# A change to a kernel

A Trainium2 kernel in raw Bass. Each change is traced through the code before it is run; then its result is given, and at the end why.

## The inputs

The reference program's inputs, by name, type and shape:

~~~text
L0_attn_a_hidden_states: float32 [16, 1024, 256]
L0_attn_a_Wq: float32 [256, 256]
L0_attn_a_Wk: float32 [256, 256]
L0_attn_a_Wv: float32 [256, 256]
L0_attn_a_Wb: float32 [256, 4]
L0_attn_a_conv_q_w: float32 [256, 4]
L0_attn_a_conv_k_w: float32 [256, 4]
L0_attn_a_conv_v_w: float32 [256, 4]
L0_attn_a_local_w: float32 [256, 7]
L0_attn_a_mid_w: float32 [256, 25]
L0_attn_a_r_w1: float32 [312, 624]
L0_attn_a_r_b1: float32 [624]
L0_attn_a_r_w2: float32 [624, 16]
L0_attn_a_r_b2: float32 [16]
L0_attn_a_mix_w: float32 [4, 64]
L0_attn_a_onorm_w: float32 [64]
L0_attn_a_Wo: float32 [256, 256]
L0_attn_b_w_qkv: float32 [768, 256]
L0_attn_b_w_out: float32 [256, 256]
L0_ffn_slot_init: float32 [64, 256]
L0_ffn_slot_scale: float32 [64, 1]
L0_ffn_w1: float32 [128, 512]
L0_ffn_b1: float32 [128]
L0_ffn_w2: float32 [64, 128]
L0_ffn_b2: float32 [64]
L0_ffn_gru_wih: float32 [768, 256]
L0_ffn_gru_whh: float32 [768, 256]
L0_ffn_gru_bih: float32 [768]
L0_ffn_gru_bhh: float32 [768]
L0_ffn_wv: float32 [256, 256]
L0_ffn_bv: float32 [256]
L0_ffn_wo: float32 [256, 256]
L0_ffn_bo: float32 [256]
L0_ffn_tau: float32 [1]
~~~

## The kernel

This version passes the check below. Parts that the changes do not touch are left out, as marked.

~~~python
from collections import namedtuple
from contextlib import ExitStack
import numpy as np
import concourse.bass as bass
from concourse import mybir
ALU = mybir.AluOpType
ACT = mybir.ActivationFunctionType
AX = mybir.AxisListType
F32 = mybir.dt.float32
BF16 = mybir.dt.bfloat16
P = 128
SEQS, L, D = 16, 1024, 256
T = L // P
HALVES = D // P
BANK = 512
NB = L // BANK
H, DH = 4, 64
MID, LOCAL = 25, 7
SHIFTS, CG = 4, 32
# ... lines 20 to 22 left out
PATHS = 4
FEATS = 14 * H
HID = 2 * (D + FEATS)
HC = -(-HID // P)
HLAST = HID - (HC - 1) * P
FLOOR = 0.01
EPS = 1e-5
SLOTS, FH, TOPK = 64, 128, 8
# ... lines 31 to 34 left out
CHUNK = 32
BLOCKS = P // CHUNK
def chain_of(eng, sem):
    count = [0]
    def settle(ins):
        count[0] += 1
        ins.then_inc(sem, 1)
        eng.wait_ge(sem, count[0])
# ... lines 43 to 47 left out
def by_blocks(ap, n):
    return ap[:].rearrange("p t (h n) -> p (t h) n", n=n)
def sems(nc, ctx, prefix, names, common=(), lent=()):
    own = {n: lent[i] if lent else ctx.enter_context(nc.semaphore(f"{prefix}_{n}")) for i, n in enumerate(names.split())}
    return named("Semaphores", **own, **{n: x for n, x in zip(COMMON.split(), common)})
def clear(nc, s):
    nums = sorted(x.num for x in s)
    first = nums[0]
    for here, after in zip(nums, nums[1:] + [None]):
        if after != here + 1:
            nc.sync.sem_clear(range(first, here + 1))
            first = after
def setup(nc, w, k, ps, s, ones_rows):
    with ExitStack() as tmp:
        def sb(name, shape, dt=F32):
            return tmp.enter_context(nc.sbuf_tensor(name, shape, dt))
# ... lines 64 to 81 left out
        wv = sb("su_wv", [P, HALVES, D])
# ... lines 83 to 86 left out
        with nc.Block() as block:
            @block.sync
            def _(sp):
                loads = [
# ... lines 91 to 97 left out
                    (onorm, w["onorm"]), (mixw, w["mixw"].rearrange("(k p) -> p k", p=P)),
                    (k.rw1[:, 0:2, :], w["rw1"][0:D].rearrange("(k p) n -> p k n", p=P)),
                    (k.rw1[0:FEATS, 2, :], w["rw1"][D:D + FEATS]),
                    (k.rb1[:, 0:HC - 1], w["rb1"][0:(HC - 1) * P].rearrange("(k p) -> p k", p=P)),
# ... lines 102 to 108 stand in the diff
                    (k.ones2, w["ones2"]),
                    (tau[:, 0:1], w["tau"]), (slot_init, w["slot_init"]), (slot_scale, w["slot_scale"]),
                    (k.w1x, w["w1T"][0:D].rearrange("(k p) n -> p k n", p=P)),
# ... lines 112 to 122 left out
                for dst, src in loads:
                    dst = dst if isinstance(dst, bass.AP) else dst[:]
                    sp.dma_start(dst, src, allow_slow_non_contiguous=True).then_inc(s.loaded, 16)
# ... lines 126 to 131 left out
            def _(pool):
                nc.gpsimd.memset(mean64[:], 1.0 / SLOTS).then_inc(s.const, 1)
                nc.gpsimd.memset(k.mhalf[:], -0.5).then_inc(s.const, 1)
# ... lines 135 to 137 left out
                nc.gpsimd.tensor_tensor(mixv[:, 1, :], mixv[:, 0, :], k.mhalf[:, 0:HALVES], ALU.pow).then_inc(s.mix_square, 1)
                nc.gpsimd.memset(ones[:], 1.0).then_inc(s.const, 1)
            @block.vector
            def _(dve):
                settle = chain_of(dve, s.dve)
                dve.wait_ge(s.all_in, 1)
                nc.vector.tensor_tensor(k.stack[:].rearrange("p n c -> p n c"), bc(taps[:], CG),
                                        eye32[:].unsqueeze(1).to_broadcast([P, (MID_STEPS + LOCAL_STEPS) * GROUPS, CG]),
                                        ALU.mult).then_inc(s.prepared, 1)
# ... lines 147 to 213 left out
        last = nc.vector.bn_stats(k.stats[:, t, :], x[:, t, :])
    settle(last)
    for t in (2 * u, 2 * u + 1):
        last = nc.vector.bn_aggr(k.mv[:, t, :], k.stats[:, t, :])
# ... lines 218 to 227 left out
def normalise_tile(nc, k, x, t):
    return nc.scalar.activation(k.xn[:, t, 0:D], x[:, t, :], ACT.Identity, bias=k.shift[:, t:t + 1],
                                scale=k.rstd[:, t:t + 1])
# ... lines 231 to 234 left out
def add_with_statistics(nc, k, s, dve, settle, out, base=None):
# ... lines 236 to 240 left out
def keep_warm(nc, k, scratch, n):
    for _ in range(n):
        nc.tensor.matmul(scratch, k.identb[:, 0:P], k.identb[:], start=True, stop=True)
# ... lines 244 to 250 left out
def turn_normed_act(nc, k, ps, s, act):
    for n in range(NB):
        act.wait_ge(s.xn_turned, HALVES * n + 1)
        nc.scalar.activation(k.xnT[:, 0, n * BANK:(n + 1) * BANK], ps[:, 4 + HALVES * n, :], ACT.Copy).then_inc(s.xn0, 1)
def turn_normed_dve(nc, k, ps, s, dve):
    for n in range(NB):
        dve.wait_ge(s.xn_turned, HALVES * n + 2)
        nc.vector.tensor_copy(k.xnT[:, 1, n * BANK:(n + 1) * BANK], ps[:, 4 + HALVES * n + 1, :]).then_inc(s.xn1, 1)
def first_norm(nc, k, ps, s, io):
    with nc.Block() as block:
# ... lines 261 to 267 left out
        def _(dve):
            settle = chain_of(dve, s.dve)
            dve.wait_ge(io.loaded, 16)
# ... lines 271 to 277 left out
        def _(pe):
            pe.wait_ge(s.next_normed, T)
            turn_normed_pe(nc, k, ps, s)
# ... lines 281 to 294 stand in the diff
        settle(nc.vector.tensor_tensor(product[:, rows, solved], X[:, j:j + 1, solved].to_broadcast(shape),
                                       block_a[:, rows, j:j + 1].to_broadcast(shape), ALU.mult))
        last = nc.vector.tensor_tensor(X[:, rows, solved], X[:, rows, solved], product[:, rows, solved], ALU.add)
        if j < columns[-1]:
            settle(last)
    return last
def project_and_convolve(nc, k, m, rep, pre, A, TT, bounce, ps, s, lc, io):
# ... lines 302 to 320 stand in the diff
        @block.gpsimd
        def _(pool):
# ... lines 323 to 403 stand in the diff
                    for h in range(H):
                        part = slice(DH * (h % 2), DH * (h % 2) + DH)
                        kt = m.kT[part, h // 2, t * P:(t + 1) * P]
                        col = (2 * j + h // 2) * P
# ... lines 408 to 447 stand in the diff
                    pe.wait_ge((s.rep0, s.rep1)[a], 16 * SHIFTS * (P // CG))
                if u >= 4:
                    pe.wait_ge(lc.evac, u - 3)
                for j in range(steps):
                    for g in range(P // CG):
                        gg = a * (P // CG) + g
                        last = nc.tensor.matmul(
                            ps[CG * g:CG * (g + 1), 4 + u % 4, :], k.stack[:, (base + j) * GROUPS + gg, :],
# ... lines 456 to 540 stand in the diff
            def convolve(i):
                tap, acc = TAPS[i], accs[i]
                for a in range(HALVES):
                    dve.wait_ge(s.tap, HALVES * i + a + 1)
                    src = pre[:, i % 2, a, :]
                    for j in range(1, 4):
                        ins = nc.vector.scalar_tensor_tensor(acc[:, a, :], src[:, j:j + L], k.cw[:, tap, a, j:j + 1],
                                                             acc[:, a, :], ALU.mult, ALU.add)
                        if j < 3:
                            settle(ins)
# ... lines 551 to 566 stand in the diff
                    nc.vector.tensor_tensor(
# ... lines 568 to 586 stand in the diff
            nc.vector.tensor_tensor(m.ev[:].rearrange("p t (h d) -> p (t h) d", h=H),
                                    m.v_tm[:].rearrange("p t (h d) -> p (t h) d", h=H), bc(m.e[:], DH), ALU.mult)
    clear(nc, io)
# ... lines 590 to 592 left out
def delta_rule(nc, k, m, A, TT, ps, s):
    Xd = m.delta_tm[:].rearrange("p t (h n) -> p (t h) n", n=2 * CHUNK)
# ... lines 595 to 598 left out
    with ExitStack() as tmp:
        def sb(name, shape):
            return tmp.enter_context(nc.sbuf_tensor(name, shape, F32))
# ... lines 602 to 605 left out
        S = sb("dr_s", [P, HALVES, P])
# ... lines 607 to 611 left out
        def bank(b, n, first=0):
# ... lines 613 to 617 left out
        def feature_sums(first, src, t, n):
            return nc.vector.tensor_reduce(m.feats[:, t, first * H:(first + n) * H].rearrange("p (n h) -> p n h", h=H),
                                           src.rearrange("p n (h d) -> p n h d", h=H), AX.X, ALU.add)
        at, y6, t6 = bank(AT_T, P), bank(L6, HALF), bank(AT_T, HALF)
        steps = [[step - lag for lag in LAGS] for step in range(T + LAGS[-1])]
        with nc.Block() as block:
            @block.gpsimd
            def _(pool):
                nc.gpsimd.memset(AT5[:], 0.0).then_inc(s.zeroed, 1)
# ... lines 627 to 643 left out
            def _(pe):
                def busy(n, start=False):
                    for _ in range(n):
                        nc.tensor.matmul(ps[:, ST, D:2 * D], k.identb[:, 0:P], k.identb[:, 0:D], start=start, stop=True,
                                         skip_group_check=True)
# ... lines 649 to 855 left out
def route(nc, k, m, ps, s):
    with ExitStack() as tmp:
        def sb(name, shape):
            return tmp.enter_context(nc.sbuf_tensor(name, shape, F32))
# ... lines 860 to 959 left out
def mix_and_project(nc, k, m, ps, s):
    with ExitStack() as tmp:
        def sb(name, shape):
            return tmp.enter_context(nc.sbuf_tensor(name, shape, F32))
        mT = sb("mi_mt", [P, HALVES, L])
        sqT = sb("mi_sqt", [P, HALVES, L])
        oT = sb("mi_ot", [P, HALVES, L])
        ms = sb("mi_ms", [P, T * H])
        scale = sb("mi_scale", [P, T * H])
        wide = sb("mi_wide", [P, T, D])
        paths = [m.local_tm, m.mid_tm, m.delta_tm, m.v_tm]
        TN, GN = T // NB, T * H // NB
        SUMS = 6
        def of(ap, n):
            return ap[:, n * TN:(n + 1) * TN, :].rearrange("p t (h d) -> p (t h) d", h=H)
        def half(n):
            return slice(n * BANK, (n + 1) * BANK)
        with nc.Block() as block:
            @block.gpsimd
            def _(pool):
                for n in range(NB):
                    cols = slice(n * GN, (n + 1) * GN)
# ... lines 982 to 985 left out
            def _(dve):
# ... lines 987 to 992 left out
                for n in range(NB):
                    dve.wait_ge(s.summed, n + 1)
                    nc.vector.tensor_scalar(ms[:, n * GN:(n + 1) * GN], ps[:, SUMS + n, 0:GN], EPS * EPS, None,
                                            ALU.add).then_inc(s.scale_in, 1)
                for n in range(NB):
                    for a in range(HALVES):
                        dve.wait_ge(s.spread, HALVES * n + a + 1)
                        nc.vector.tensor_tensor(oT[:, a, half(n)], mT[:, a, half(n)], ps[:, HALVES * n + a, :],
                                                ALU.mult).then_inc(s.ot, 1)
                add_with_statistics(nc, k, s, dve, settle, lambda u: ps[:, 4 + u, :], base=k.x0)
            @block.scalar
            def _(act):
                for n in range(NB):
                    for a in range(HALVES):
                        act.wait_ge(s.mixed, HALVES * n + a + 1)
                        nc.scalar.activation(sqT[:, a, half(n)], ps[:, HALVES * n + a, :], ACT.Square,
                                             scale=k.mixc[:, a:a + 1]).then_inc(s.square, 1)
                    for a in range(HALVES):
                        nc.scalar.activation(mT[:, a, half(n)], ps[:, HALVES * n + a, :], ACT.Copy).then_inc(s.kept, 1)
                for n in range(NB):
                    act.wait_ge(s.scale, n + 1)
                    nc.scalar.activation(of(wide, n), bc(scale[:, n * GN:(n + 1) * GN], DH), ACT.Copy).then_inc(s.wide, 1)
                normalise(nc, k, s, act, k.x1)
            @block.tensor
            def _(pe):
                def mix(n, some):
                    for i in some:
                        pe.wait_ge(s.part, PATHS * n + i + 1)
                        for a in range(HALVES):
                            for j in range(TN):
                                last = nc.tensor.matmul(ps[:, HALVES * n + a, j * P:(j + 1) * P],
                                                        paths[i][:, n * TN + j, a * P:(a + 1) * P], k.ident[:],
                                                        start=(i == 0 and j == 0), stop=(i == PATHS - 1),
                                                        skip_group_check=True)
                            if i == PATHS - 1:
                                last.then_inc(s.mixed, 1)
                def sum_squares(n):
                    for a in range(HALVES):
                        pe.wait_ge(s.square, HALVES * n + a + 1)
# ... lines 1032 to 1038 stand in the diff
                    pe.wait_ge(s.wide, n + 1)
                    pe.wait_ge(s.kept, HALVES * (n + 1))
                    for a in range(HALVES):
                        for j in range(TN):
# ... lines 1043 to 1046 left out
                def project(n):
                    pe.wait_ge(s.ot, HALVES * (n + 1))
                    for t in range(n * TN, (n + 1) * TN):
                        for a in range(HALVES):
                            last = nc.tensor.matmul(ps[:, 4 + t // 2, (t % 2) * D:(t % 2 + 1) * D], oT[:, a, t * P:(t + 1) * P],
                                                    k.wo[:, a, :], start=(t % 2 == 0 and a == 0), stop=(a == HALVES - 1),
                                                    skip_group_check=True)
                        if t % 2:
                            last.then_inc(s.out, 1)
# ... lines 1056 to 1067 left out
def slot_ffn(nc, k, ps, s, tag, io=None, store=None, load=None):
    with ExitStack() as tmp:
        def sb(name, shape):
            return tmp.enter_context(nc.sbuf_tensor(name, shape, F32))
        hT = sb(f"{tag}_ht", [FH, L])
        lg = sb(f"{tag}_lg", [P, T, SLOTS])
        left = sb(f"{tag}_left", [P, T, SLOTS])
# ... lines 1075 to 1268 left out
RATIO = float(AD) ** -0.5
# ... lines 1270 to 1306 left out
def softmax_attention(nc, k, ps, s, stacked, ones_rows):
    with ExitStack() as tmp:
        def sb(name, shape, dt=F32):
            return tmp.enter_context(nc.sbuf_tensor(name, shape, dt))
# ... lines 1311 to 1516 left out
        with nc.Block() as block:
# ... lines 1518 to 1661 left out
            def _(sp):
                def stack(g, which, cols, done):
                    a, low = g // 2, (g % 2) * GH * AD
                    sp.wait_ge((s.first, s.second, s.third)[which], done)
                    for dst, src, order in ((qs, parts[0], Q_PARTS), (ks, parts[1], K_PARTS)):
                        for c in range(NCOMB):
                            if order[c] == which:
                                sp.dma_start(dst[AD * c:AD * (c + 1), g % NBUF, :, cols],
                                             src[low:low + GH * AD, which, a, cols])\
                                    .then_inc(s.stacked_late if cols.start else stacked[g], 16)
                def rows(h):
                    g, n = h // NB, h % NB
                    sp.wait_ge(s.ring_out, turn_use(h) + 1)
                    sp.dma_start(qs[NCOMB * AD:QROWS, g % NBUF, :, n * BANK:(n + 1) * BANK],
                                 mrow[:, h % 2, :]).then_inc((s.m_rows0, s.m_rows1)[n], 16)
# ... lines 1677 to 1698 left out
COMMON = "dve var rstd xn_turned xn0 xn1"
SET_OF = {"su": 1, "pc": 2, "dr": 1, "ro": 0, "mi": 1, "ff": 0, "sa": 1}
LENT_BY = {"ro": "pc"}
# ... lines 1702 to 1709 stand in the diff
    "mi": "part mixed square kept summed scale_in scale wide spread ot out",
    "ff": "h_ps h logits shifted exp alpha gathered at_ps alphat gi git_ps git gates rz_in rz n_in n mem memt_ps memt "
          "values_ps values out x_out next_normed next_turned next_kept",
    "sa": "const ones first second third rest qk_ps v_ps v_out slot_ready slot_free merged split m_turned m_rows0 m_rows1 scores ring_out "
          "sums o_out osb_turned pool masked stacked_late out turned ot1",
}
def sequence(nc, k, ps, s, stacked, bounce, ones_rows, store, load):
    with ExitStack() as first:
        def sf(name, shape):
            return first.enter_context(nc.sbuf_tensor(name, shape, F32))
        paths = sf("paths", [P, PATHS, T, D])
        m = named(
# ... lines 1722 to 1725 left out
            k_tm=sf("k_tm", [P, T, D]), ev=k.x1,
            beta=sf("beta", [P, T * H]), ss=sf("ss", [P, 2, T * H]),
            rn=sf("rn", [P, 2, T * H]), negd=sf("negd", [P, T * H]), e=sf("e", [P, T * H]),
            prob=sf("prob", [P, T * H, PATHS]))
        with ExitStack() as inner:
            pre = inner.enter_context(nc.sbuf_tensor("pre", [P, 2, HALVES, 3 + L], F32))
            TT = pre[:].rearrange("p i a l -> p (i a l)")[:, 0:T * H * P].rearrange("p (t n) -> p t n", t=T)
            A = inner.enter_context(nc.sbuf_tensor("A", [P, T, H * P], F32))
            with nc.sbuf_tensor("rep", [P, GROUPS, PAD + L], F32) as rep:
# ... lines 1735 to 1741 left out
def build(nc, w, y):
    with ExitStack() as ctx:
        def sb(name, shape, dt=F32):
            return ctx.enter_context(nc.sbuf_tensor(name, shape, dt))
        ps = ctx.enter_context(nc.psum_tensor("ps", [P, 8, BANK], F32))
# ... lines 1747 to 1760 stand in the diff
            bihn=sb("bihn", [SLOTS, D]), wvo=sb("wvo", [P, HALVES, D]), bvo=sb("bvo", [SLOTS, D]),
            wqkvT=sb("wqkvT", [P, HALVES, 3 * D]), woutT=sb("woutT", [P, HALVES, D]),
            mhalf=sb("mhalf", [P, 2 * T * H]),
            x0=sb("x0", [P, T, D]), x1=sb("x1", [P, T, D]), xn=sb("xn", [P, T, D + 1]), xnT=sb("xnT", [P, HALVES, L]),
# ... lines 1765 to 1776 left out
        bounce = nc.dram_tensor("bounce", [3, BLOCKS, T * H, CHUNK, CHUNK], F32, kind="Internal").ap()
        with nc.Block() as block:
            @block.sync
            def _(sp):
                sp.dma_start(k.x0[:], next_x_view[SEQS - 1]).then_inc(s["io"].loaded, 16)
                sp.sem_inc(s["io"].stored, 16 * NB)
# ... lines 1783 to 1785 left out
        with nc.Block() as block:
            @block.sync
            def _(sp):
                sp.wait_ge(s["io"].loaded, 16)
                sp.wait_ge(s["io"].stored, 16 * NB)
def laid_out(inputs):
    def a(name):
        return np.asarray(inputs[name])
    def lags(w, taps, steps):
        padded = np.zeros((D, SHIFTS * steps), w.dtype)
        padded[:, :taps] = w[:, ::-1]
        return padded.reshape(GROUPS, CG, steps, SHIFTS).transpose(3, 1, 2, 0).reshape(P, steps * GROUPS)
# ... lines 1798 to 1810 stand in the diff
        "Wo": a(own + "Wo"), "onorm": np.tile(a(own + "onorm_w"), P // DH)[:, None],
        "mixw": a(own + "mix_w").reshape(-1),
        "rw1": a(own + "r_w1")[feature_rows], "rb1": a(own + "r_b1"), "rw2": np.pad(a(own + "r_w2"), ((0, 0), (0, CG - H * PATHS))),
        "gather": np.tile(np.eye(CG, H * PATHS, dtype=np.float32), (P // CG, 1)), "rb2": rows(a(own + "r_b2"), P),
        "ident": np.eye(P, dtype=np.float32),
        "identb": np.tile(np.eye(P, dtype=np.float32), (1, 4)),
# ... lines 1817 to 1823 stand in the diff
        "bih": rows(a(ffn + "gru_bih"), SLOTS), "bhh": rows(a(ffn + "gru_bhh"), SLOTS),
        "wv": a(ffn + "wv"), "woT": a(ffn + "wo").T,
        "bvb": np.broadcast_to(a(ffn + "bv")[:, None], (D, SLOTS)), "bo": rows(a(ffn + "bo"), SLOTS),
# ... lines 1827 to 1839 left out
~~~

## The check

Each version is built for the chip and then run in the instruction-level simulator with its race detector on. The run must end, and the outputs must be finite and agree with the reference within bounds. A version can fail by a data race, a semaphore race, a deadlock, NaN or inf, wrong values, a read of memory that it has not written, or a refusal by the build. The simulator fills memory that was never written with NaN and refuses most reads of bytes that still belong to an earlier tile.

## Change 1, to the kernel above

~~~diff
--- before.py
+++ after.py
@@ -102,7 +102,7 @@
                     (k.rb1[0:HLAST, HC - 1:HC], w["rb1"][(HC - 1) * P:HID].rearrange("(p k) -> p k", k=1)),
                     (k.rw2[:, 0:HC - 1, :], w["rw2"][0:(HC - 1) * P].rearrange("(k p) n -> p k n", p=P)),
                     (k.rw2[0:HLAST, HC - 1, :], w["rw2"][(HC - 1) * P:HID]),
-                    (k.rb2, w["rb2"]), (k.gather, w["gather"]),
+                    (k.rb2, w["rb2"]), (k.gather, w["gather"]), (k.pick, w["pick"]),
                     (k.ident, w["ident"]), (b_raw[:, 0:4 * P], w["identb"]),
                     (k.incl, w["incl"]),
                     (b_raw[:, 4 * P:5 * P], w["causal"]), (b_raw[:, 5 * P:], w["causalT"]),
@@ -281,14 +281,14 @@
     clear(nc, s)
 def early_features(m):
     return m.prob[:].rearrange("p n c -> p (n c)").rearrange("p (t f h) -> p t f h", t=T, h=H)
-def substitution_tensors(m):
-    def two_squares(ap):
-        flat = ap.rearrange("p t d -> p (t d)").rearrange("p (s i j) -> p s i j", i=CHUNK, j=CHUNK)
-        return flat[:, 0], flat[:, 1]
-    block_a, (X, XT) = two_squares(m.delta_tm)[0], two_squares(m.local_tm)
-    return block_a, XT, X, XT
-def substitute(nc, dve, settle, m, columns):
-    block_a, product, X, _ = substitution_tensors(m)
+def substitution_tensors(m, TT):
+    def two_squares(flat):
+        both = flat.rearrange("p (s i j) -> p s i j", i=CHUNK, j=CHUNK)
+        return both[:, 0], both[:, 1]
+    return (*two_squares(TT.rearrange("p t n -> p (t n)")[:, 0:2 * CHUNK * CHUNK]),
+            *two_squares(m.local_tm.rearrange("p t d -> p (t d)")))
+def substitute(nc, dve, settle, tensors, columns):
+    block_a, product, X, _ = tensors
     for j in columns:
         rows, solved = slice(j + 1, CHUNK), slice(0, j + 1)
         shape = [P, CHUNK - 1 - j, j + 1]
@@ -302,19 +302,30 @@
     def channel_major(ap):
         return ap.rearrange("p t d -> p (t d)").rearrange("p (a l) -> p a l", a=HALVES)
     vT = channel_major(m.delta_tm)
-    accs = [channel_major(m.k_tm[:]), channel_major(m.v_tm), channel_major(m.k_tm[:])]
-    sq = [channel_major(m.local_tm), channel_major(m.mid_tm)]
+    accs = [channel_major(m.k_tm[:]), channel_major(m.v_tm), channel_major(m.mid_tm)]
+    BEHIND = 2 * (3 + L) + 2
+    sq = [channel_major(m.local_tm),
+          pre[:].rearrange("p i a l -> p (i a l)")[:, BEHIND:BEHIND + HALVES * L].rearrange("p (a l) -> p a l", a=HALVES)]
+    rows_of = [k.x1[:, 0:2, :].rearrange("p t d -> p (t d)"), m.mid_tm[:, 0:2, :].rearrange("p t d -> p (t d)")]
     outs = [m.kT, vT, m.qT]
-    AB, SUMS = 6, 7
+    ROWS, PICKED = (7, 0), (6, 1)
     TAPS = (1, 2, 0)
     GRAM = (4, 0, 2, 4)
-    BETA, SS = slice(0, T * H), (slice(2 * T * H, 3 * T * H), slice(4 * T * H, 5 * T * H))
+    NT = BANK // P
+    PICKS = (4 * H, 2 * H)
     Xd = m.delta_tm
-    block_a, product, X, XT = substitution_tensors(m)
+    tensors = substitution_tensors(m, TT)
+    block_a, product, X, XT = tensors
+    scratch = T // 2
+    def picked(i, kind):
+        cols = ps[:, PICKED[i], 0:NT * PICKS[i]].rearrange("p (j n h) -> p n j h", j=NT, h=H)
+        return cols[:, NB * kind:NB * (kind + 1)]
+    def by_halves(ap):
+        return ap.rearrange("p (n j h) -> p n j h", n=NB, h=H)
     def out_cm(a, col, n):
         r, c = 4 * a + col // D, col % D
         return k.xn[:, r:r + n // D, 0:D] if n >= D else k.xn[:, r, c:c + n]
-    units = [(c, a, n) for c in range(2) for a in range(HALVES) for n in range(NB)]
+    units = [(0, a, n) for a in range(HALVES) for n in range(NB)] + [(1, a, n) for n in range(NB) for a in range(HALVES)]
     def rows(b):
         return slice(CHUNK * b, CHUNK * (b + 1))
     with nc.Block() as block:
@@ -323,81 +334,102 @@
             nc.gpsimd.memset(pre[:, :, :, 0:3], 0.0).then_inc(s.padded, 1)
             pool.wait_ge(s.padded, 1)
             nc.gpsimd.memset(rep[:, :, 0:PAD + SHIFTS - 1], 0.0).then_inc(s.padded, 1)
-            X = substitution_tensors(m)[2]
-            pool.wait_ge(s.sums, HALVES)
+            pool.wait_ge(s.rows_ps, 1)
             nc.gpsimd.memset(X, 0.0).then_inc(s.unit, 1)
             pool.wait_ge(s.unit, 1)
             nc.gpsimd.memset(X.rearrange("p i j -> p (i j)")[:, 0:CHUNK * CHUNK:CHUNK + 1], 1.0).then_inc(s.unit, 1)
-            pool.wait_ge(s.conv, 3 * HALVES)
-            nc.gpsimd.memset(TT, 0.0).then_inc(lc.zeroed, 1)
+            pool.wait_ge(s.ss, 1)
+            nc.gpsimd.tensor_tensor(m.rn[:, 0, :], m.ss[:, 0, :], k.mhalf[:, 0:T * H], ALU.pow).then_inc(lc.rnorm, 1)
+            pool.wait_ge(s.turned, T)
+            pool.wait_ge(s.rep0, 16 * SHIFTS * (P // CG))
+            pool.wait_ge(s.rep1, 16 * SHIFTS * (P // CG))
+            nc.gpsimd.memset(Xd[:], 0.0).then_inc(lc.zeroed, 1)
+            pool.wait_ge(s.rows_ps, 2)
+            nc.gpsimd.memset(TT[:, scratch:], 0.0).then_inc(lc.zeroed, 1)
             pool.wait_ge(s.ss, 2)
-            nc.gpsimd.tensor_tensor(m.rn[:], m.ss[:], k.mhalf[:].rearrange("p (i n) -> p i n", i=2),
-                                    ALU.pow).then_inc(lc.rnorm, 1)
+            nc.gpsimd.tensor_tensor(m.rn[:, 1, :], m.ss[:, 1, :], k.mhalf[:, 0:T * H], ALU.pow).then_inc(lc.rnorm, 1)
             pool.wait_ge(lc.inverse, 1)
-            nc.gpsimd.memset(Xd[:], 0.0).then_inc(lc.zeroed, 1)
+            nc.gpsimd.memset(TT[:, 0:scratch], 0.0).then_inc(lc.zeroed, 1)
         @block.sync
         def _(sp):
-            def copies(a):
+            def copies(a, shifts):
                 sp.wait_ge(s.silu, HALVES + a + 1)
-                for sh in range(SHIFTS):
+                for sh in shifts:
                     for g in range(P // CG):
                         sp.dma_start(rep[CG * sh:CG * (sh + 1), a * (P // CG) + g, PAD + sh:PAD + L],
                                      vT[CG * g:CG * (g + 1), a, 0:L - sh]).then_inc((s.rep0, s.rep1)[a], 16)
             sp.wait_ge(s.padded, 2)
-            copies(0)
-            copies(1)
+            copies(0, range(SHIFTS))
             sp.wait_ge(s.a, T)
             for b in range(BLOCKS):
                 part = slice(CHUNK * b, CHUNK * (b + 1))
                 sp.dma_start(bounce[0, b].rearrange("g r c -> r g c"),
                              by_blocks(A, P)[part, :, part]).then_inc(s.blocks_out, 16)
-            sp.wait_ge(s.rep0, 16 * SHIFTS * (P // CG))
+            copies(1, range(SHIFTS // 2))
             sp.wait_ge(s.blocks_out, 16 * BLOCKS)
-            block_a = substitution_tensors(m)[0]
-            sp.wait_ge(s.turned, T)
+            sp.wait_ge(s.conv, 3 * HALVES)
             sp.dma_start(block_a, bounce[0].rearrange("b g r c -> (b g) r c")).then_inc(lc.blocks, 16)
+            copies(1, range(SHIFTS // 2, SHIFTS))
             sp.wait_ge(lc.inverse, 1)
             sp.dma_start(bounce[1].rearrange("b g r c -> (b g) r c"), X).then_inc(lc.inverse_out, 16)
             sp.wait_ge(lc.inverse, 2)
-            sp.dma_start(bounce[2].rearrange("b g r c -> (b g) r c"), XT).then_inc(lc.inverse_out, 16)
-            sp.wait_ge(lc.inverse_out, 32)
-            sp.wait_ge(lc.zeroed, 2)
+            sp.dma_start(bounce[2].rearrange("b g r c -> (b g) r c"), XT).then_inc(lc.turned_out, 16)
+            sp.wait_ge(lc.inverse_out, 16)
+            sp.wait_ge(lc.zeroed, 1)
+            for b in range(BLOCKS - 1):
+                left = CHUNK * (b % 2)
+                sp.dma_start(by_blocks(Xd, 2 * CHUNK)[rows(b), :, left:left + CHUNK],
+                             bounce[1, b].rearrange("g r c -> r g c")).then_inc(lc.inverse_in, 16)
+            sp.wait_ge(lc.turned_out, 16)
+            sp.wait_ge(lc.zeroed, 3)
             for b in range(BLOCKS):
-                if b < 3:
-                    left = CHUNK * (b % 2)
-                    sp.dma_start(by_blocks(Xd, 2 * CHUNK)[rows(b), :, left:left + CHUNK],
-                                 bounce[1, b].rearrange("g r c -> r g c")).then_inc(lc.inverse_in, 16)
                 sp.dma_start(by_blocks(TT, P)[rows(b), :, rows(b)],
                              bounce[2, b].rearrange("g r c -> r g c")).then_inc(lc.inverse_in, 16)
             sp.wait_ge(lc.inverse_in, 16 * (2 * BLOCKS - 1))
         @block.tensor
         def _(pe):
+            def project(i, w, a):
+                for n in range(NB):
+                    u = (i * HALVES + a) * NB + n
+                    if u >= 4:
+                        pe.wait_ge(s.pre, u - 3)
+                    for c in range(HALVES):
+                        last = nc.tensor.matmul(ps[:, u % 4, :], w[:, c, a * P:(a + 1) * P],
+                                                k.xnT[:, c, n * BANK:(n + 1) * BANK],
+                                                start=(c == 0), stop=(c == HALVES - 1))
+                    last.then_inc(s.proj, 1)
+            def betas():
+                for n in range(NB):
+                    for a in range(HALVES):
+                        nc.tensor.matmul(ps[rows(2 * n + a), ROWS[0], :], k.wb[:, a, :],
+                                         k.xnT[:, a, n * BANK:(n + 1) * BANK], start=True, stop=False, skip_group_check=True)
+            def sums_of_squares(i):
+                pe.wait_ge(s.squared, HALVES * (i + 1))
+                for n in range(NB):
+                    for a in range(HALVES):
+                        last = nc.tensor.matmul(ps[rows(2 * n + a), ROWS[i], :], k.ones2[:],
+                                                sq[i][:, a, n * BANK:(n + 1) * BANK], start=(i == 1), stop=True,
+                                                skip_group_check=True)
+                last.then_inc(s.rows_ps, 1)
+            def pick(i):
+                pe.wait_ge(s.rows, i + 1)
+                for j in range(NT):
+                    last = nc.tensor.matmul(ps[:, PICKED[i], j * PICKS[i]:(j + 1) * PICKS[i]], rows_of[i][:, j * P:(j + 1) * P],
+                                            k.pick[:, 0:PICKS[i]], start=(j == 0), stop=True, skip_group_check=True)
+                last.then_inc(s.picked, 1)
             def to_token_major(i):
                 pe.wait_ge(s.silu, HALVES * (i + 1))
-                if i == 0:
-                    pe.wait_ge(s.a, 6)
                 for u in range(T // 2):
-                    if i == 1:
+                    if i == 0:
+                        pe.wait_ge(s.a, (4, 4, 6, 6)[u])
+                        pe.wait_ge(s.pre, 3 * HALVES * NB)
+                    else:
                         pe.wait_ge(s.tm, u + 1)
                     for j in range(2):
                         for a in range(HALVES):
                             last = nc.tensor.transpose(ps[:, u, j * D + a * P:j * D + (a + 1) * P],
                                                        outs[i][:, a, (2 * u + j) * P:(2 * u + j + 1) * P], k.ident[:])
                     last.then_inc(s.turned, 1)
-            def sums_of_squares(i, a):
-                pe.wait_ge(s.squared, HALVES * i + a + 1)
-                for t in range(T):
-                    first = SS[i].start + t * H + 2 * a
-                    last = nc.tensor.matmul(ps[:, SUMS, first:first + 2], sq[i][:, a, t * P:(t + 1) * P], k.ones2[:],
-                                            start=(i == 0 and a == 0 and t == 0), stop=True, skip_group_check=True)
-                last.then_inc(s.sums, 1)
-            def betas(t):
-                for c in range(HALVES):
-                    last = nc.tensor.matmul(ps[:, AB, t * H:(t + 1) * H], k.xnT[:, c, t * P:(t + 1) * P],
-                                            k.wb[:, c, :], start=(t == 0 and c == 0), stop=(c == HALVES - 1),
-                                            skip_group_check=True)
-                if t == T - 1:
-                    last.then_inc(s.beta, 1)
             def gram(u):
                 for j in range(2):
                     t = 2 * u + j
@@ -408,40 +440,36 @@
                         last = nc.tensor.matmul(ps[:, GRAM[u] + h % 2, col:col + P], kt, kt,
                                                 start=(j == 0 and h < 2), stop=True, skip_group_check=True)
                 last.then_inc(s.gram, 1)
-            for i, w in enumerate((k.wk, k.wv, k.wq)):
+            def turn_path(c, some):
+                for v in some:
+                    pe.wait_ge(*((lc.tm, v + 1) if c else (s.tm, T)))
+                    for j in range(2):
+                        for aa in range(HALVES):
+                            last = nc.tensor.transpose(ps[:, v, j * D + aa * P:j * D + (aa + 1) * P],
+                                                       out_cm(aa, (2 * v + j) * P, P), k.ident[:])
+                    last.then_inc(lc.turned, 1)
+            for i, w in enumerate((k.wk, k.wv)):
                 for a in range(HALVES):
-                    for n in range(NB):
-                        u = (i * HALVES + a) * NB + n
-                        if u >= 4:
-                            pe.wait_ge(s.pre, u - 3)
-                        for c in range(HALVES):
-                            last = nc.tensor.matmul(ps[:, u % 4, :], w[:, c, a * P:(a + 1) * P],
-                                                    k.xnT[:, c, n * BANK:(n + 1) * BANK],
-                                                    start=(c == 0), stop=(c == HALVES - 1))
-                            if c == HALVES - 1:
-                                last.then_inc(s.proj, 1)
-                            if i == 2:
-                                betas(HALVES * (u - 8) + c)
+                    project(i, w, a)
+            betas()
+            for a in range(HALVES):
+                project(2, k.wq, a)
+            sums_of_squares(0)
             pe.wait_ge(s.silu, HALVES)
             gram(0)
+            pick(0)
+            pe.wait_ge(s.pre, 10)
+            gram(1)
             pe.wait_ge(s.pre, 3 * HALVES * NB)
-            gram(1)
-            sums_of_squares(0, 0)
             gram(2)
-            sums_of_squares(0, 1)
-            pe.wait_ge(s.tanh, 1)
-            keep_warm(nc, k, ps[:, AB, :], 6)
+            keep_warm(nc, k, ps[:, ROWS[0], :], 3)
             pe.wait_ge(s.a, 2)
             gram(3)
-            pe.wait_ge(s.ss, 1)
-            for a in range(HALVES):
-                sums_of_squares(1, a)
-            to_token_major(0)
-            to_token_major(1)
-            keep_warm(nc, k, ps[:, AB, :], 4)
+            for i in range(2):
+                to_token_major(i)
+            keep_warm(nc, k, ps[:, ROWS[0], :], 4)
             pe.wait_ge(s.padded, 2)
             pe.wait_ge(s.a, T)
-            pe.wait_ge(s.ss, 2)
             for u, (c, a, n) in enumerate(units):
                 steps, base = ((MID_STEPS, 0), (LOCAL_STEPS, MID_STEPS))[c]
                 if u in (0, NB):
@@ -456,85 +484,104 @@
                             rep[:, gg, PAD + n * BANK - SHIFTS * j:PAD + (n + 1) * BANK - SHIFTS * j],
                             start=(j == 0), stop=(j == steps - 1))
                 last.then_inc(lc.conv, 1)
-                if u % 4 == 3:
-                    c = u // 4
-                    pe.wait_ge(lc.evac, u + 1)
-                    for v in range(T // 2):
-                        pe.wait_ge(*((lc.tm, v + 1) if c else (s.tm, T)))
-                        for j in range(2):
-                            for aa in range(HALVES):
-                                last = nc.tensor.transpose(
-                                    ps[:, v, j * D + aa * P:j * D + (aa + 1) * P],
-                                    out_cm(aa, (2 * v + j) * P, P), k.ident[:])
-                        last.then_inc(lc.turned, 1)
+                if u == 1:
+                    pe.wait_ge(s.tm, T)
+                    sums_of_squares(1)
+                if u == 2:
+                    pick(1)
+                if u == 4:
+                    pe.wait_ge(lc.evac, 4)
+                    pe.wait_ge(s.ss, 2)
+                    turn_path(0, range(T // 2))
+                if u == 6:
+                    pe.wait_ge(lc.evac, 6)
+                    turn_path(1, range(T // 4))
+            pe.wait_ge(lc.evac, 8)
+            turn_path(1, range(T // 4, T // 2))
             keep_warm(nc, k, ps[:, 4, :], 8)
         @block.scalar
         def _(act):
-            def evacuate(i, halves):
-                for a in halves:
-                    for n in range(NB):
-                        u = (i * HALVES + a) * NB + n
-                        act.wait_ge(s.proj, u + 1)
-                        if i == 2:
-                            act.wait_ge(s.conv, a + 1)
-                        nc.scalar.activation(pre[:, i % 2, a, 3 + n * BANK:3 + (n + 1) * BANK], ps[:, u % 4, :],
-                                             ACT.Copy).then_inc(s.pre, 1)
-            def silu(i, halves=range(HALVES)):
-                for a in halves:
-                    act.wait_ge(s.conv, HALVES * i + a + 1)
-                    nc.scalar.activation(outs[i][:, a, :], accs[i][:, a, :], ACT.Silu).then_inc(s.silu, 1)
+            def evacuate(i, a):
+                for n in range(NB):
+                    u = (i * HALVES + a) * NB + n
+                    act.wait_ge(s.proj, u + 1)
+                    if i == 2:
+                        act.wait_ge(s.conv, a + 1)
+                    nc.scalar.activation(pre[:, i % 2, a, 3 + n * BANK:3 + (n + 1) * BANK], ps[:, u % 4, :],
+                                         ACT.Copy).then_inc(s.pre, 1)
+            def first_tap(i, a):
+                act.wait_ge(s.padded, 1)
+                act.wait_ge(s.pre, (i * HALVES + a + 1) * NB)
+                nc.scalar.activation(accs[i][:, a, :], pre[:, i % 2, a, 0:L], ACT.Copy,
+                                     scale=k.cw[:, TAPS[i], a, 0:1]).then_inc(s.tap, 1)
+            def silu(i, a):
+                act.wait_ge(s.conv, HALVES * i + a + 1)
+                nc.scalar.activation(outs[i][:, a, :], accs[i][:, a, :], ACT.Silu).then_inc(s.silu, 1)
             def square(i, a):
                 act.wait_ge(s.silu, HALVES * 2 * i + a + 1)
                 nc.scalar.activation(sq[i][:, a, :], outs[2 * i][:, a, :], ACT.Square).then_inc(s.squared, 1)
-            def first_tap(i, a):
-                act.wait_ge(s.padded, 1)
-                act.wait_ge(s.pre, (i * HALVES + a + 1) * NB)
-                if i == 2:
-                    act.wait_ge(s.silu, a + 1)
-                nc.scalar.activation(accs[i][:, a, :], pre[:, i % 2, a, 0:L], ACT.Copy,
-                                     scale=k.cw[:, TAPS[i], a, 0:1]).then_inc(s.tap, 1)
+            def keep_rows(i):
+                act.wait_ge(s.rows_ps, i + 1)
+                nc.scalar.activation(rows_of[i], ps[:, ROWS[i], :], ACT.Copy).then_inc(s.rows, 1)
             def to_token_major(i, dst):
                 for u in range(T // 2):
                     act.wait_ge(s.turned, i * (T // 2) + u + 1)
                     nc.scalar.activation(dst[:, 2 * u:2 * u + 2, :].rearrange("p t d -> p (t d)"), ps[:, u, :],
                                          ACT.Copy).then_inc(s.tm, 1)
-            for i in range(2):
-                for a in range(HALVES):
-                    evacuate(i, (a,))
-                    first_tap(i, a)
-            silu(0)
-            for a in range(HALVES):
-                evacuate(2, (a,))
-                first_tap(2, a)
-                silu(1, (a,))
-                square(0, a)
-            act.wait_ge(s.beta, 1)
-            nc.scalar.activation(m.beta[:], ps[:, AB, BETA], ACT.Tanh, scale=0.5).then_inc(s.tanh, 1)
-            for a in range(HALVES):
-                silu(2, (a,))
-                square(1, a)
-            to_token_major(0, m.k_tm[:])
-            to_token_major(1, m.v_tm)
-            act.wait_ge(s.tm, T)
-            act.wait_ge(s.sums, 2 * HALVES)
-            act.wait_ge(io.stored, 16 * NB)
-            nc.scalar.activation(m.ev[:], m.v_tm, ACT.Square).then_inc(lc.square, 1)
-            for c, dst in enumerate((m.mid_tm, m.local_tm)):
-                for u in range(4 * c, 4 * c + 4):
-                    a, n = units[u][1:]
-                    act.wait_ge(lc.conv, u + 1)
-                    nc.scalar.activation(out_cm(a, n * BANK, BANK), ps[:, 4 + u % 4, :].rearrange("p (r d) -> p r d", d=D),
-                                         ACT.Copy).then_inc(lc.evac, 1)
-                    if u == 4:
-                        act.wait_ge(lc.summed, 1)
-                        act.wait_ge(lc.tm, T // 2)
-                        nc.scalar.activation(m.ev[:], m.mid_tm, ACT.Square).then_inc(lc.square, 1)
-                if c:
-                    act.wait_ge(lc.inverse_out, 32)
-                for v in range(T // 2):
+            def keep_unit(u):
+                a, n = units[u][1:]
+                act.wait_ge(lc.conv, u + 1)
+                nc.scalar.activation(out_cm(a, n * BANK, BANK), ps[:, 4 + u % 4, :].rearrange("p (r d) -> p r d", d=D),
+                                     ACT.Copy).then_inc(lc.evac, 1)
+            def keep_path(c, dst, some):
+                for v in some:
                     act.wait_ge(lc.turned, c * (T // 2) + v + 1)
                     nc.scalar.activation(dst[:, 2 * v:2 * v + 2, :].rearrange("p t d -> p (t d)"),
                                          ps[:, v, :], ACT.Copy).then_inc(lc.tm, 1)
+            for a in range(HALVES):
+                evacuate(0, a)
+                first_tap(0, a)
+            for a in range(HALVES):
+                evacuate(1, a)
+                first_tap(1, a)
+                silu(0, a)
+            silu(1, 0)
+            for a in range(HALVES):
+                square(0, a)
+            silu(1, 1)
+            act.wait_ge(io.stored, 16 * NB)
+            keep_rows(0)
+            evacuate(2, 0)
+            act.wait_ge(s.ss, 1)
+            nc.scalar.activation(by_halves(m.beta[:]), picked(0, 1), ACT.Tanh, scale=0.5).then_inc(s.tanh, 1)
+            first_tap(2, 0)
+            evacuate(2, 1)
+            first_tap(2, 1)
+            to_token_major(0, m.k_tm[:])
+            to_token_major(1, m.v_tm)
+            silu(2, 0)
+            act.wait_ge(s.tm, T)
+            nc.scalar.activation(m.ev[:], m.v_tm, ACT.Square).then_inc(lc.square, 1)
+            silu(2, 1)
+            for a in range(HALVES):
+                square(1, a)
+            keep_unit(0)
+            keep_unit(1)
+            keep_rows(1)
+            keep_unit(2)
+            keep_unit(3)
+            keep_path(0, m.mid_tm, range(T // 2))
+            keep_unit(4)
+            act.wait_ge(lc.summed, 1)
+            act.wait_ge(lc.tm, T // 2)
+            nc.scalar.activation(m.ev[:], m.mid_tm, ACT.Square).then_inc(lc.square, 1)
+            keep_unit(5)
+            keep_unit(6)
+            act.wait_ge(lc.inverse_out, 16)
+            act.wait_ge(lc.turned_out, 16)
+            keep_path(1, m.local_tm, range(T // 4))
+            keep_unit(7)
+            keep_path(1, m.local_tm, range(T // 4, T // 2))
         @block.vector
         def _(dve):
             settle = chain_of(dve, s.dve)
@@ -551,16 +598,15 @@
                         else:
                             ins.then_inc(s.conv, 1)
             dve.wait_ge(s.padded, 1)
-            for i in range(3):
+            for i in range(2):
                 convolve(i)
+            dve.wait_ge(s.picked, 1)
+            nc.vector.tensor_scalar(by_halves(m.ss[:, 0, :]), picked(0, 0), 1e-12, None, ALU.add).then_inc(s.ss, 1)
+            dve.wait_ge(s.ss, 1)
+            settle(nc.vector.reciprocal(m.negd[:], m.ss[:, 0, :]))
             dve.wait_ge(s.tanh, 1)
             settle(nc.vector.tensor_scalar(m.beta[:], m.beta[:], 0.5, 0.5, ALU.mult, ALU.add))
-            dve.wait_ge(s.sums, HALVES)
-            nc.vector.tensor_scalar(m.ss[:, 0, :], ps[:, SUMS, SS[0]], 1e-12, None, ALU.add).then_inc(s.ss, 1)
-            dve.wait_ge(s.ss, 1)
-            settle(nc.vector.reciprocal(m.negd[:], m.ss[:, 0, :]))
-            settle(nc.vector.tensor_tensor(m.negd[:], m.negd[:], m.beta[:], ALU.mult))
-            settle(nc.vector.tensor_scalar(m.negd[:], m.negd[:], -1.0, None, ALU.mult))
+            settle(nc.vector.scalar_tensor_tensor(m.negd[:], m.negd[:], -1.0, m.beta[:], ALU.mult, ALU.mult))
             for u in range(T // 2):
                 dve.wait_ge(s.gram, u + 1)
                 for odd in range(2):
@@ -568,19 +614,23 @@
                         by_blocks(A, P)[:, 2 * u * H + odd:(2 * u + 2) * H:2],
                         ps[:, GRAM[u] + odd, :].rearrange("p (g n) -> p g n", n=P),
                         bc(m.negd[:, 2 * u * H + odd:(2 * u + 2) * H:2], P), ALU.mult).then_inc(s.a, 1)
-            dve.wait_ge(s.sums, 2 * HALVES)
-            nc.vector.tensor_scalar(m.ss[:, 1, :], ps[:, SUMS, SS[1]], 1e-12, None, ALU.add).then_inc(s.ss, 1)
-            dve.wait_ge(s.unit, 2)
-            dve.wait_ge(lc.blocks, 16)
-            substitute(nc, dve, settle, m, range(CHUNK - 1)).then_inc(lc.inverse, 1)
-            dve.wait_ge(lc.inverse, 1)
-            nc.vector.tensor_copy(XT, X.rearrange("p i j -> p j i")).then_inc(lc.inverse, 1)
+            convolve(2)
             early = early_features(m)
-            for i, path in enumerate((m.v_tm, m.mid_tm)):
+            def feature_sums(i, path):
                 dve.wait_ge(lc.square, i + 1)
                 nc.vector.tensor_reduce(early[:, :, 3 - i, :], m.ev[:].rearrange("p t (h d) -> p t h d", h=H), AX.X, ALU.add)\
                     .then_inc(lc.summed, 1)
                 nc.vector.tensor_reduce(early[:, :, 1 - i, :], path.rearrange("p t (h d) -> p t h d", h=H), AX.X, ALU.add)
+            feature_sums(0, m.v_tm)
+            dve.wait_ge(s.unit, 2)
+            dve.wait_ge(lc.blocks, 16)
+            settle(substitute(nc, dve, settle, tensors, range(CHUNK // 2)))
+            dve.wait_ge(s.picked, 2)
+            nc.vector.tensor_scalar(by_halves(m.ss[:, 1, :]), picked(1, 0), 1e-12, None, ALU.add).then_inc(s.ss, 1)
+            substitute(nc, dve, settle, tensors, range(CHUNK // 2, CHUNK - 1)).then_inc(lc.inverse, 1)
+            dve.wait_ge(lc.inverse, 1)
+            nc.vector.tensor_copy(XT, X.rearrange("p i j -> p j i")).then_inc(lc.inverse, 1)
+            feature_sums(1, m.mid_tm)
             dve.wait_ge(lc.summed, 2)
             dve.wait_ge(lc.rnorm, 1)
             settle(nc.vector.tensor_tensor(m.e[:], m.rn[:, 0, :], m.beta[:], ALU.mult))
@@ -1032,7 +1082,7 @@
                         for j in range(TN):
                             t = n * TN + j
                             last = nc.tensor.matmul(ps[:, SUMS + n, j * H + 2 * a:j * H + 2 * a + 2],
-                                                    sqT[:, a, t * P:(t + 1) * P], k.ones2[:],
+                                                    sqT[:, a, t * P:(t + 1) * P], k.ones2[:, 0:2],
                                                     start=(a == 0 and j == 0), stop=True, skip_group_check=True)
                     last.then_inc(s.summed, 1)
                 def spread_scale(n):
@@ -1702,8 +1752,8 @@
 SETUP_SEMS = "loaded all_in const prepared hs pe back kept mix_square"
 SEMS = {
     "io": "loaded stored",
-    "pc": "padded proj pre tap conv silu beta tanh turned tm squared sums ss gram a blocks_out unit rep0 rep1",
-    "lc": "blocks square summed conv evac turned tm zeroed rnorm inverse inverse_out inverse_in",
+    "pc": "padded proj pre tap conv silu squared rows_ps rows picked tanh ss gram a turned tm blocks_out unit rep0 rep1",
+    "lc": "blocks square summed conv evac turned tm zeroed rnorm inverse inverse_out turned_out inverse_in",
     "dr": "zeroed products square summed d_products d_square d_summed at_ps at5 at6 y5_ps z "
           "x_ps x10 t01 t23 y6_ps y6 t_ps t6 kq attn ks r u_ps u s_ps state o o_out",
     "ro": "feats ft_ps ft h1_ps h1 partial_ps partial logits shifted exp",
@@ -1747,14 +1797,14 @@
         k = named(
             "Constants",
             wq=sb("wq", [P, HALVES, D]), wk=sb("wk", [P, HALVES, D]), wv=sb("wv", [P, HALVES, D]),
-            wb=sb("wb", [P, HALVES, H]), cw=sb("cw", [P, 3, HALVES, 4]),
+            wb=sb("wb", [P, HALVES, CG]), pick=sb("pick", [P, 4 * H]), cw=sb("cw", [P, 3, HALVES, 4]),
             stack=sb("stack", [P, (MID_STEPS + LOCAL_STEPS) * GROUPS, CG]),
             wo=sb("wo", [P, HALVES, D]), mixc=sb("mixc", [P, HALVES]),
             rw1=sb("rw1", [P, 3, HID]), rb1=sb("rb1", [P, HC]), rw2=sb("rw2", [P, HC, CG]), gather=sb("gather", [P, H * PATHS]),
             rb2=sb("rb2", [P, H * PATHS]),
             ident=sb("ident", [P, P]), identb=sb("identb", [P, 4 * P], BF16),
             incl=sb("incl", [P, P]),
-            causal=sb("causal", [P, P], BF16), causalT=sb("causalT", [P, P], BF16), ones2=sb("ones2", [P, 2]),
+            causal=sb("causal", [P, P], BF16), causalT=sb("causalT", [P, P], BF16), ones2=sb("ones2", [P, CG]),
             invtau=sb("invtau", [P, 1]), w1x=sb("w1x", [P, HALVES, FH]), w2T=sb("w2T", [FH, SLOTS]),
             b2=sb("b2", [P, SLOTS]), wihT=sb("wihT", [P, HALVES, 3 * D]), hs=sb("hs", [SLOTS, D]),
             hbias=sb("hbias", [FH, 1]), grz=sb("grz", [SLOTS, 2 * D]), hn=sb("hn", [SLOTS, D]),
@@ -1798,13 +1848,17 @@
     def rows(v, n):
         return np.broadcast_to(v.reshape(1, -1), (n, v.size))
     i, j = np.arange(P)[:, None], np.arange(P)[None, :]
+    half, wanted, col = (np.arange(4 * H)[None, :] // H) % NB, np.arange(4 * H)[None, :] // (NB * H), np.arange(4 * H)[None, :] % H
+    group, row = i // CG, i % CG
+    of_sum = (wanted == 0) & (row == col % HALVES) & (group == HALVES * half + col // HALVES)
+    of_beta = (wanted == 1) & (row == H + col) & (group // HALVES == half)
     order = (2, 6, 0, 3, 7, 1, 8, 10, 12, 4, 5, 9, 11, 13)
     feature_rows = np.concatenate([np.arange(D)] + [D + n * H + np.arange(H) for n in order])
     own, ffn = "L0_attn_a_", "L0_ffn_"
     stack_rows = np.arange(D).reshape(AG, GH, AD).transpose(0, 2, 1).reshape(-1)
     qkv_rows = np.concatenate([stack_rows, D + stack_rows, 2 * D + np.arange(D)])
     out = {
-        "x": np.roll(a(own + "hidden_states"), -1, axis=0), "Wq": a(own + "Wq"), "Wk": a(own + "Wk"), "Wv": a(own + "Wv"), "Wb": a(own + "Wb"),
+        "x": np.roll(a(own + "hidden_states"), -1, axis=0), "Wq": a(own + "Wq"), "Wk": a(own + "Wk"), "Wv": a(own + "Wv"), "Wb": np.pad(a(own + "Wb"), ((0, 0), (H, CG - 2 * H))),
         "cw": np.stack([a(own + f"conv_{n}_w") for n in "qkv"]),
         "taps": np.concatenate([lags(a(own + "mid_w"), MID, MID_STEPS), lags(a(own + "local_w"), LOCAL, LOCAL_STEPS)], 1),
         "eye32": np.tile(np.eye(CG, dtype=np.float32), (SHIFTS, 1)),
@@ -1817,7 +1871,7 @@
         "incl": (j >= i).astype(np.float32),
         "causal": np.where(j > i, NEG, 0.0).astype(np.float32),
         "causalT": np.where(i > j, NEG, 0.0).astype(np.float32),
-        "ones2": ((i // DH) == j[:, 0:2]).astype(np.float32),
+        "ones2": ((i // DH) == j[:, 0:CG]).astype(np.float32), "pick": (of_sum | of_beta).astype(np.float32),
         "tau": rows(a(ffn + "tau"), P), "slot_init": a(ffn + "slot_init"), "slot_scale": a(ffn + "slot_scale"),
         "w1T": a(ffn + "w1").T, "b1": a(ffn + "b1")[:, None], "w2T": a(ffn + "w2").T, "b2": rows(a(ffn + "b2"), P),
         "wihT": a(ffn + "gru_wih").T, "whhT": a(ffn + "gru_whh").T,
~~~

### Trace

**Step 1. The hunks in order.**
- `loads` gains `(k.pick, w["pick"])`.
- `substitution_tensors(m, TT)` puts `block_a` and `product` in `TT`; `X`, `XT` stay in `local_tm`.
- `project_and_convolve` setup: `accs[2]` moves to `mid_tm`, `sq[1]` to `pre`; `rows_of` uses `x1` and `mid_tm`; banks are `ROWS=(7,0)`, `PICKED=(6,1)`; local-path units run n before a.
- - Pool and sync: three staged memsets on `lc.zeroed`, two `ALU.pow` instructions on `lc.rnorm`, split `copies(1)`, new `lc.turned_out`.
- PE: beta and squares as rows, `pick`, `turn_path`. Scalar and vector queues are reordered.
- `mix_and_project` slices `ones2[:, 0:2]`. Semaphore names, constants `wb`, `pick`, `ones2` and host arrays change.

**Step 2. Does the arithmetic of the rows survive?** `betas` writes `ps[rows(2 * n + a), 7, :]`, 32 partitions each, so group 2n+a holds half a of the contraction. `Wb` is padded 4 before and 24 after, so beta sits in rows 4 to 7. `sums_of_squares(0)` adds with `start=False`; `ones2` has non-zero columns 0 and 1 only, so heads 2a and 2a+1 sit in rows 0 and 1. `pick` then sums both groups of half n for beta (`group // HALVES == half`) and takes one row for a square sum (head 3: group 2n+1, row 1). Column j*16 + kind*8 + n*4 + h becomes position (n, j, h), and t = 4n + j. The two layouts agree. For i=1, 8 columns suffice, since only kind 0 is read.

**Step 3. Accumulate bits in banks 7 and 6.** The Trainium skill's PSUM page says a `first_mm` matmul clears bits over the bank and the quadrants written. Each `betas` group is its own quadrant, so the second start does not clear the first's bits, and the squares accumulate. In `pick`, only j=0 starts; j=1 to 3 find clear bits on disjoint columns and overwrite.

**Step 4. Aliases in `pre`.** One row is 4*1027 = 4108 floats. `BEHIND` = 2056, so `sq[1]` covers 2056 to 4103: in bounds, inside `pre[:,1]`, which begins at 2054. Its last readers are taps and convolution 1; `square(1, 0)` waits `s.silu` 5, which needs `s.conv` 5. `block_a` is 0 to 1023 and `product` 1024 to 2047, in `pre[:,0]`. The DMA waits `s.conv, 3 * HALVES`, so the q convolution has stopped reading. `TT[:, scratch:]` begins at 4*512 = 2048, past `product`; its memset waits `s.rows_ps` 2, when PE has read `sq[1]`. `TT[:, 0:scratch]` is cleared after `lc.inverse` 1, the last substitution's own increment. The `XT` copy reads only `X`. No overlap is left unordered.

**Step 5. `local_tm`, `mid_tm`, `x1`, `delta_tm`.** `X` is cleared after `s.rows_ps` 1, so `sq[0]` is free. `rows_of[0]` in `x1` is written after `io.stored`. Its PE reads end before `s.turned` 8, which precedes the `ev` square. `accs[2]` in `mid_tm` is read by the two last silus; `square(1, 0)` and `square(1, 1)` wait `s.silu` 5 and 6 before `keep_rows(1)` overwrites the first 512 floats. `keep_path(0, ...)` overwrites those after `lc.turned`, behind `pick(1)` on PE. `Xd` is cleared after `s.turned` 8 and both full `rep` counts, so no copy still reads `vT`. `keep_path(1, ...)` waits both outgoing DMAs before touching `X` or `XT`.

**Step 6. Bank sharing.** Bank 6 is read by both VectorE (`picked(0, 0)`) and ScalarE (`picked(0, 1)`). The skill says two engines reading one bank and quadrant collide. ScalarE waits `s.ss` 1, which the VectorE read itself increments; ordered. Bank 7: `keep_warm` follows `pick(0)`, which waited `s.rows` 1. `gram(1)` in banks 0, 1 waits `s.pre` 10; `gram(2)` in 2, 3 waits 12; `gram(3)` in 4, 5 waits `s.a` 2. `to_token_major(0)` takes banks 0, 1 after `s.a` 4 and 2, 3 after 6. `sums_of_squares(1)` in bank 0 waits `s.tm` 8, which also frees bank 1 for `pick(1)`. `turn_path(0)` waits `s.ss` 2 for bank 1; bank 0's read ended before `s.rows` 2. Convolution unit 2 in bank 6 follows `s.a` 8, after tanh.

**Step 7. Can the queues block each other?** PE projections u = 8 to 11 need `s.pre` 5 to 8, all from k and v. `sums_of_squares(0)` needs squares, which need `s.conv` 1 to 3; VectorE gives those first. ScalarE `keep_rows(0)` frees `pick(0)`, VectorE raises `s.ss`, ScalarE does tanh, and VectorE goes on to grams. Grams 1 and 2 need q evacuations, queued after tanh without a wait on grams. All grams precede `convolve(2)`, whose taps precede the token-major copies.

Midway, VectorE waits `s.picked` 2 inside the substitution. That needs units 0, 1, `keep_rows(1)` and unit 2, which needs `rep1`. The remaining `rep1` copies are issued by sync before its wait on `lc.inverse`, so there is no cycle. `turn_path(0)` needs `s.ss` 2, raised before the second half. `feature_sums(0)` needs only the first `ev` square. At the end, `keep_path(1)`'s first half waits the two DMAs; unit 7 does not depend on it, and `lc.evac` 8 follows.

**Step 8. Local-path order.** Units 4 and 5 are (a 0, n 0) and (a 1, n 0). With `lc.evac` 6 reached, `turn_path(1, range(2))` reads tokens 0 to 511 of both halves; units 6 and 7 write tokens 512 on. Unit 4 overwrites `xn` only after `keep_path(0)` saw `lc.turned` 4. The `rep1` wait at u = `NB` = 2 still meets a = 1.

**Step 9. Counts.** `lc.inverse_in` gets 3 + 4 = 7 DMAs, as waited. `lc.rnorm` 1 now means `rn[:, 0, :]`, the part VectorE reads. `lc.zeroed` 1 and 3 are raised by one queue in order; each core serves Pool instructions in order, so the count of all cores is too. `inverse_out` and `turned_out` carry one DMA each, so 16 means that transfer landed.

**Step 10. Operands.** The picked views have three free dims and one PSUM tensor input; `scalar_tensor_tensor` reads SBUF. `ones2` is sliced in `mix_and_project`. The `s.loaded` total and the `wb` load are left out. Constants grow by about 400 bytes per partition; the total cannot be formed.

**Step 11. Weighing.** No printed line gives a fault. The riskiest access is `block_a` landing in `pre` under the q convolution, closed by `sp.wait_ge(s.conv, 3 * HALVES)`; next is the shared read of bank 6, closed by `act.wait_ge(s.ss, 1)`. The remaining doubt lies in unprinted lines and space. The forecast is a pass.

Verdict before the run: it passes the check (chance of passing: 86 in 100).

### Result

The version passed the check. It also gave the right result on a Trainium2 chip.

## Why change 1 passed

A near version failed with a data race:

~~~text
PsumBankConflict: PSUM bank conflict (core 0): Activation READ(ps) and the earlier DVE READ(ps) both use PSUM bank 6, partitions 0-31, and nothing orders them: the earlier instruction is DVE instruction #63 and engine Activation is only synchronized with DVE instructions through #62.
[cut]
~~~

From that version to this one:

~~~diff
--- before.py
+++ after.py
@@ -553,5 +553,5 @@
             keep_rows(0)
             evacuate(2, 0)
-            act.wait_ge(s.picked, 1)
+            act.wait_ge(s.ss, 1)
             nc.scalar.activation(by_halves(m.beta[:]), picked(0, 1), ACT.Tanh, scale=0.5).then_inc(s.tanh, 1)
             first_tap(2, 0)
~~~

The easiest place to break is bank 6. `ROWS, PICKED = (7, 0), (6, 1)` gives `PICKED[0]` = 6, which holds both the key sums and the beta sums. VectorE reads `picked(0, 0)` for `m.ss[:, 0, :]`, and ScalarE reads `picked(0, 1)` for tanh.

The columns are disjoint, but the PSUM page of the Trainium skill says two engines on one bank and quadrant collide, reads against reads included. The message applies the same rule.

In the near version both engines wait only for `s.picked` 1, which PE raises, so either read may start first. The message names a ScalarE and a VectorE read of `ps`, bank 6, partitions 0-31, with VectorE's #63 unordered; #63 is likely the `m.ss[:, 0, :]` instruction.

Here `act.wait_ge(s.ss, 1)` waits on the increment that this VectorE read itself carries, so its completion precedes tanh. It also implies `s.picked` 1, because VectorE waited for that first. No cycle arises: VectorE needs tanh only afterwards, at `dve.wait_ge(s.tanh, 1)`.

The trace in hindsight. The forecast was right, and step 6 decided it: it named the two readers of bank 6 and closed the pair with `s.ss` 1. One step holds a false statement. Step 7 says "Grams 1 and 2 need q evacuations, queued after tanh". `gram(1)` waits `s.pre` 10, which `evacuate(2, 0)` reaches, and that call stands before tanh; only `evacuate(2, 1)`, needed by `gram(2)`, stands after it. The absence of a cycle still holds, since `evacuate(2, 0)` waits on projections and `s.conv` 1 only.

Step 10 left the `s.loaded` total, the `wb` load and the space sum open as unprinted; the pass settles that the build accepts them and the check's values agree.

To carry over. When a change packs results for two engines into one PSUM bank and quadrant, check that something, such as a wait on the other read's own increment, orders one engine's read after the other's, not merely both after the matmul that filled the bank; disjoint columns and read-only access do not help.
